# A change to a kernel

A Trainium2 kernel in raw Bass. Each change is traced through the code before it is run; then its result is given, and at the end why.

## The inputs

From the reference program:

~~~python
kernel_name = 'mk_decoder_postln_d1_seqx_r8_d9b96c'
~~~

The reference program's inputs, by name, type and shape:

~~~text
x: float32 [1, 1024, 128]
ctx_1024: float32 [1, 6404, 128]
L0_attn_U: float32 [128, 32]
L0_xattn_Wq: float32 [128, 128]
L0_xattn_bq: float32 [128]
L0_xattn_Wk: float32 [128, 128]
L0_xattn_bk: float32 [128]
L0_xattn_Wv: float32 [128, 128]
L0_xattn_bv: float32 [128]
L0_xattn_Wo: float32 [128, 128]
L0_xattn_bo: float32 [128]
L0_ffn_clip_x: float32 [1]
L0_ffn_clip_down: float32 [1]
L0_ffn_w_gate: float32 [352, 128]
L0_ffn_w_up: float32 [352, 128]
L0_ffn_w_down: float32 [128, 352]
~~~

## The kernel

This version passes the check below. Parts that the changes do not touch are left out, as marked.

~~~python
import math
from contextlib import ExitStack
import concourse.bass as bass
from concourse import mybir
F32 = mybir.dt.float32
BF16 = mybir.dt.bfloat16
I32 = mybir.dt.int32
ALU = mybir.AluOpType
ACT = mybir.ActivationFunctionType
AX = mybir.AxisListType
P = 128
D = 128
R = 32
T = 1024
TQ = T // P
HQ = 512
S = 6404
NT = -(-S // P)
LAST = S - (NT - 1) * P
CT = 3
NC = NT // CT
CK = CT * P
H = 16
DH = D // H
G = 4
NG = H // G
R2 = 2
G2 = G // R2
KR = 59
W2 = P // R2
K_LOAD = 16 * 3 * R2
Q_LOAD = 16 * 4 * R2
BU = 3
KS = 4
BPC = CT * G // BU
NP = 8
VPC = 4
AHEAD = 5
V_AHEAD = 2 * VPC
DVE_ROWS = 5
PHASES = NG * (T // HQ)
LAST_UNITS = (CT - 1) * G + 1
LAST_BPC = LAST_UNITS // BU
BPP = (NC - 1) * BPC + LAST_BPC
BLOCKS = PHASES * BPP
I = 352
IT = -(-I // P)
ISPANS = [(P, 0, 2), (I - 2 * P, 2, 3)]
EPS = 1e-5
QMAX = 127.0
ROUND = 1.5 * 2.0 ** 23
SCORE_LIMIT = 60.0
SCALE = float(DH) ** -0.5
LOG2E = math.log2(math.e)
QSCALE = SCALE * LOG2E
EW = 512
EH = EW // 2
E_BLOCK = BPC - 2
E_UNITS = NC - 2
EXP2_LEAD = 0x3aae0400
EXP2 = [753.2197875976562, 522.0919799804688, 180.93934631347656,
        41.8090705871582, 7.287810325622559]
E_MIN = -116.0
E_STEPS = 12
E_TAKEN = 4
assert NT == NC * CT and 2 * BPC == NP and NC % KS == 1 and NG % KS == 0 and LAST <= P // G
assert LAST_UNITS % BU == 0 and LAST_BPC == 3 and BLOCKS % NP == 0
def decoder_layer(nc, x, ctx_in, U, Wq, bq, Wk, bk, Wv, bv, Wo, bo, clip_x, clip_down,
                  w_gate, w_up, w_down, out, score_limit=SCORE_LIMIT):
    stack = ExitStack()
    with stack:
        def sb(name, shape, dt=F32):
            return stack.enter_context(nc.sbuf_tensor(name, shape, dt))
        def sem(name):
            return stack.enter_context(nc.semaphore(name))
        k_parts_dram = nc.dram_tensor("k_parts_dram", [NC, 3, P, CK], BF16, kind="Internal")
        q_parts_dram = nc.dram_tensor("q_parts_dram", [2, 3, P, HQ], BF16, kind="Internal")
        shift_dram = nc.dram_tensor("shift_dram", [2, NG, 3, G, HQ], BF16, kind="Internal")
        ps = stack.enter_context(nc.psum_tensor("ps", [P, 8, 512], F32))
        ACC = [6, 7]
# ... lines 81 to 122 left out
        bias_turned = sb("bias_turned", [2, D])
        k_parts = sb("k_parts", [P, 4, 3, CK], BF16)
        q_parts = sb("q_parts", [P, 2, 3, HQ], BF16)
        qf = sb("qf", [P, 2, HQ])
        qr = sb("qr", [P, 2, HQ])
        k_abs = sb("k_abs", [P, NC])
        q_abs = sb("q_abs", [P, 2])
        kq_max = sb("kq_max", [P, 3])
# ... lines 131 to 135 left out
        v_op = sb("v_op", [P, 2, CT, G * (DH + 1)])
        probs = sb("probs", [P, NP, BU, 512])
        e_t = sb("e_t", [P, EW])
        e_f = sb("e_f", [P, EW])
        e_u = sb("e_u", [P, EW])
        e_pow = sb("e_pow", [P, EW], I32)
        acc_sb = sb("acc_sb", [P, HQ])
        acc_t = sb("acc_t", [P, HQ // R, R])
        att_rden = sb("att_rden", [P, HQ // R])
        att_rows = sb("att_rows", [P, HQ])
# ... lines 146 to 166 left out
        act_s = sb("act_s", [P, 8])
        gu_s = sb("gu_s", [P, 2, IT])
        xq_t = sb("xq_t", [P, T], BF16)
        probs_flat = probs.rearrange("p n u t -> p (n u t)")
        attn_e = probs_flat[:, (NP * BU * 512 - TQ * T):].rearrange("p (j t) -> p j t", j=TQ)
        kr = probs[:, 0].rearrange("p u t -> p (u t)").rearrange("p (k t) -> p k t", k=4)
        hq = k_parts.rearrange("p a b c -> p (a b c)")[:, 0:IT * T].rearrange("p (i t) -> p i t", i=IT)
# ... lines 174 to 193 left out
        k_loaded = [sem(f"k_loaded{i}") for i in range(KS)]
        q_loaded = [sem("q_loaded0"), sem("q_loaded1")]
        v_staged = sem("v_staged")
        scores_done, probs_ready, values_done = sem("scores_done"), sem("probs_ready"), sem("values_done")
        acc_step, e_step, e_probs = sem("acc_step"), sem("e_step"), sem("e_probs")
        e_pow_ready = sem("e_pow_ready")
        att_ready, o_written = sem("att_ready"), sem("o_written")
        g_k_loaded, g_q_loaded = sem("g_k_loaded"), sem("g_q_loaded")
        g_scores_done, g_max_taken = sem("g_scores_done"), sem("g_max_taken")
# ... lines 203 to 205 left out
        class Chain:
            def __init__(self, engine, semaphore):
                self.engine, self.semaphore, self.count = engine, semaphore, 0
            def step(self, instruction):
                self.count += 1
                instruction.then_inc(self.semaphore, 1)
                self.engine.wait_ge(self.semaphore, self.count)
        x_rows = x.rearrange("a (p j) d -> (a p) j d", j=TQ)
        out_rows = out.rearrange("a (p j) d -> (a p) j d", j=TQ)
        ctx_flat = ctx_in.rearrange("a s d -> (a s) d")
        ctx_rows = ctx_flat[0:(NT - 1) * P, :].rearrange("(p j) d -> p j d", j=NT - 1)
        def row_bc(ap):
            v = ap.rearrange("(a n) -> a n", a=1)
            return bass.AP(v.tensor, v.offset, [[0, P], [1, ap.shape[0]]])
        def e_count(ph, c):
            return ph * E_UNITS + max(c - 1, 0) + 1
        def e_low(ap):
            return ap.bitcast(mybir.dt.int16).rearrange("p (t w) -> p t w", w=2)[:, :, 0]
        block = stack.enter_context(nc.Block())
        def load_k(sp, slot, chunk, group, signal, counter=None, count=None):
            src = k_parts_dram[chunk, 0, group, :]
            rows = P // (NG * R2)
            starts = [[sp.snap(src.offset + n * (P * CK) + r * (rows * CK)) for r in range(R2)]
                      for n in range(3)]
            if counter is not None:
                sp.wait_ge(counter, count)
            for r in range(R2):
                for part, (a, copies) in enumerate(((0, 3), (24, 3), (48, 1))):
                    sp.dma_start(k_op[W2 * r + a:W2 * r + a + DH * copies, slot, :, :
                                      ].rearrange("p i t -> p (i t)"),
                                 bass.AP(src.tensor, starts[part][r],
                                         [[G2 * CK, DH], [0, copies], [1, G2 * CK]])
                                 ).then_inc(signal, 16)
        def load_q(sp, slot, half, group_rows, group, signal, counter=None, count=None):
            src = q_parts_dram[half, 0, group_rows, :]
            rows = P // (NG * R2)
# ... lines 242 to 314 left out
            def load_ctx(c0, k):
                sp.dma_start(ctx_nat[:, k % 4], ctx_rows[:, bass.ds((c0 + k) * CT, CT), :]
                             ).then_inc(ctx_loaded[k % 4], 16)
            def store_k(c0, k):
                sp.wait_ge(k_parts_ready, c0 + (k + 1))
                sp.dma_start(k_parts_dram[c0 + k].rearrange("a p t -> p a t"), k_parts[:, k % 4]
                             ).then_inc(k_parts_written[k % 4], 16)
# ... lines 322 to 374 left out
            def all_written():
                for slot in range(4):
                    sp.wait_ge(k_parts_written[slot], 16 * len(range(slot, NC, 4)))
# ... lines 378 to 389 left out
                def load(slot, before, chunk, group):
                    load_k(sp, slot, chunk, slice(32 * group, 32 * group + 32), k_loaded[slot],
                           scores_done, before + AHEAD)
# ... lines 393 to 413 left out
        def _(pool):
# ... lines 415 to 435 left out
            def third_part(c0, k):
                pool.wait_ge(k_mid_ready, c0 + (k + 1))
                pool.tensor_tensor(k_parts[:, k % 4, 2, :], kr[:, k % 4, :], k_parts[:, k % 4, 1, :],
                                   ALU.subtract).then_inc(k_parts_ready, 1)
# ... lines 440 to 462 left out
            pool.tensor_tensor(
                x1_bo[:], x1[:],
                bass.AP(bo_bc[:].tensor, bo_bc[:].offset, [list(bo_bc[:].ap[0]), [0, TQ], [1, D]]),
                ALU.add).then_inc(x1_bo_ready, 1)
            def stage(slot, m, tile, head):
                pool.wait_ge(v_ready, NC + 1)
                pool.wait_ge(values_done, m * VPC + VPC)
                pool.tensor_copy(
                    v_op[:, slot].rearrange("p j (h d) -> p j h d", h=G),
                    v_all[:, bass.ds(tile, CT), head:head + G, :]).then_inc(v_staged, 1)
            def powers(ph, c):
                pool.wait_ge(e_step, E_STEPS * (e_count(ph, c) - 1) + 2)
                pool.tensor_scalar(e_pow[:], e_low(e_t[:]), float(2 ** 23), float(EXP2_LEAD),
                                   ALU.mult, ALU.add).then_inc(e_pow_ready, 1)
            for ph in range(PHASES):
                for c in range(NC):
                    m = ph * NC + c
                    stage(m % 2, m, c * CT, ph % NG * G)
                    if c != 1 and c < NC - 1:
                        powers(ph, c)
        @block.scalar
        def _(act):
            chain = Chain(act, act_step)
# ... lines 486 to 493 left out
            act.activation(y_sq[:], y_rhs[0:R, :], ACT.Square).then_inc(act_setup, 1)
            def turn_ctx(c0, k, first):
                act.wait_ge(ctx_turned, c0 + (k + 1))
                if not (first and k < 2):
                    act.wait_ge(v_projected, c0 + (k - 1))
                act.activation(ctx_t[:, k % 2, :], ps[:, k % 2, 0:CK], ACT.Copy).then_inc(ctx_t_ready, 1)
            def whole(c0, k, first):
                act.wait_ge(k_projected, c0 + (k + 1))
                if not (first and k < 2):
                    act.wait_ge(k_r_ready, c0 + (k - 1))
                act.activation(kf[:, k % 2, :], ps[:, 2 + k % 2, 0:CK], ACT.Identity,
                               bias=bias_cols[:, 0:1]).then_inc(kf_ready, 1)
            def first_part(c0, k, first):
                if not first:
                    act.wait_ge(k_parts_written[k % 4], c0 * 4 + 16 * (k // 4))
                act.wait_ge(kf_ready, c0 + (k + 1))
                act.activation(k_parts[:, k % 4, 0, :], kf[:, k % 2, :], ACT.Copy
                               ).then_inc(k_hi_ready, 1)
            def second_part(c0, k):
                act.wait_ge(k_r_ready, c0 + (k + 1))
                act.activation(k_parts[:, k % 4, 1, :], kr[:, k % 4, :], ACT.Copy
                               ).then_inc(k_mid_ready, 1)
            def prepare(c0, k, first, fresh):
                if not fresh or k >= 1:
                    if first and k == 1:
                        act.wait_ge(dve_setup, V_BIAS)
                    whole(c0, k - 1, first)
                turn_ctx(c0, k, first)
                if not fresh or k >= 1:
                    first_part(c0, k - 1, first)
                if not fresh or k >= 2:
                    second_part(c0, k - 2)
# ... lines 526 to 549 left out
            for half in range(2):
                act.wait_ge(pe_setup, SETUP_Q + half)
                chain.step(act.activation(qf[:, half, :], ps[:, 6 + half, :], ACT.Identity,
                                          bias=bias_cols[:, 1:2], scale=QSCALE))
                act.activation(q_parts[:, half, 0, :], qf[:, half, :], ACT.Copy).then_inc(act_setup, 1)
            with act.Fori(2, NC // 4) as r:
                for k in range(4):
# ... lines 557 to 563 left out
            act.wait_ge(k_parts_ready, NC)
            def exponentials(b, count, columns=BU * 512):
                act.wait_ge(scores_done, count)
                bank = BU * (b % 2)
                act.activation(probs[:, b % NP].rearrange("p u t -> p (u t)")[:, 0:columns],
                               ps[:, bank:bank + BU, :].rearrange("p u t -> p (u t)")[:, 0:columns],
                               ACT.Exp, scale=1.0 / LOG2E).then_inc(probs_ready, 1)
            def shared(s):
                return BU * 512 - EW if s == E_BLOCK else BU * 512
            for ph in range(PHASES):
                f = ph * BPP
                for s in range(BPC):
                    exponentials(f + s, f + (s + 1 + AHEAD), shared(s))
                for s in range(BPC, 2 * BPC):
                    exponentials(f + s, f + (s + 1 + AHEAD))
                with act.Fori(0, E_UNITS // 2) as r:
                    for s in range(2 * BPC, 4 * BPC):
                        exponentials(f + s, r * (2 * BPC) + (f + s + 1 + AHEAD), shared(s % BPC))
                for s in range((NC - 1) * BPC, BPP):
                    exponentials(f + s, f + (s + 1 + AHEAD))
            act.wait_ge(pe_tail, TAIL_ATT_T)
            act.activation(o_t[32 * (NG - 1):P, HQ:T], ps[32 * (NG - 1):P, 1, :], ACT.Copy
                           ).then_inc(act_tail, 1)
            act.preload_act_table(ACT.Sqrt)
            def norm(signal, target):
                act.wait_ge(dve_tail, signal)
                for j in range(DVE_ROWS, TQ):
                    last = act.activation(target[:, j, :], res[:, j, :], ACT.Identity,
                                          scale=rstd[:, j:j + 1], bias=shift[:, j:j + 1])
                return last
# ... lines 594 to 617 left out
        def spread(dve, js):
            for j in js:
                last = dve.bn_stats(stats[:, j, :], res[:, j, :])
            return last
        def moments(dve):
            for j in range(TQ):
                last = dve.bn_aggr(mean_var[:, j, :], stats[:, j, :])
            return last
        def normalise(dve, target, js):
            for j in js:
                last = dve.tensor_scalar(target[:, j, :], res[:, j, :], mean_var[:, j, 0:1],
                                         rstd[:, j:j + 1], ALU.subtract, ALU.mult)
            return last
        @block.vector
        def _(dve):
# ... lines 633 to 672 left out
            def ffn_weights():
                dve.wait_ge(ffn_w_loaded, FFN_LOADS)
                for rows, a, b in ISPANS:
                    dve.tensor_reduce(w_gu_max[0:rows, :, a:b], w_gu[0:rows, :, a:b, :], AX.X, ALU.max,
                                      apply_absolute_value=True)
                chain.step(dve.tensor_reduce(w_dn_s[:, 0:1], w_dn[:], AX.X, ALU.max,
                                             apply_absolute_value=True))
                for rows, a, b in ISPANS:
                    dve.tensor_scalar(w_gu_scale[0:rows, :, a:b], w_gu_max[0:rows, :, a:b], 1.0 / QMAX,
                                      None, ALU.mult)
                chain.step(dve.tensor_scalar(w_dn_s[:, 1:2], w_dn_s[:, 0:1], 1.0 / QMAX, None, ALU.mult))
                for rows, a, b in ISPANS:
                    dve.reciprocal(w_gu_inv[0:rows, :, a:b], w_gu_scale[0:rows, :, a:b])
                chain.step(dve.reciprocal(w_dn_s[:, 2:3], w_dn_s[:, 1:2]))
                each = [(w_gu[0:rows, n, i, :], w_gu_inv[0:rows, n, i:i + 1], w_gu_q[0:rows, n, i, :])
                        for rows, a, b in ISPANS for i in range(a, b) for n in range(2)]
                each.append((w_dn[:], w_dn_s[:, 2:3], w_dn_q[:]))
                for w, inv, _ in each:
                    last = dve.tensor_scalar(w, w, inv, QMAX, ALU.mult, ALU.min)
                chain.step(last)
                for w, _, _ in each:
                    last = dve.tensor_scalar(w, w, -QMAX - 1.0, ROUND, ALU.max, ALU.add)
                chain.step(last)
                for w, _, q in each:
                    last = dve.tensor_scalar(q, w, ROUND, None, ALU.subtract)
                dve.tensor_scalar(dn_diag[:], ident[:], w_dn_s[:, 1:2], None, ALU.mult)
                chain.step(last)
            ffn_weights()
            chain.step(dve.memset(gmax[:], 0.0))
            dve.wait_ge(attn_e_ready, TQ)
            chain.step(dve.reciprocal(attn_rden[:], attn_den[:]))
            dve.wait_ge(pe_setup, SETUP_OT)
            for j in range(TQ):
# ... lines 706 to 735 left out
            def largest():
                dve.wait_ge(k_abs_ready, NC)
                dve.tensor_reduce(kq_max[:, 0:1], k_abs[:], AX.X, ALU.max)
                chain.step(dve.tensor_reduce(kq_max[:, 1:2], q_abs[:], AX.X, ALU.max))
                dve.tensor_tensor(kq_max[:, 2:3], kq_max[:, 0:1], kq_max[:, 1:2], ALU.mult
                                  ).then_inc(dve_setup, 1)
# ... lines 742 to 753 left out
            dve.tensor_tensor(v_all[:, NT - 1].rearrange("p (g k) d -> p g k d", k=G),
                              v_all[:, NT - 1].rearrange("p (g k) d -> p g k d", k=G),
                              bass.AP(last_rows[:].tensor, last_rows[:].offset,
                                      [list(last_rows[:].ap[0]), [0, NG], [1, G], [0, DH + 1]]),
                              ALU.mult).then_inc(v_ready, 1)
            def add_acc(ph):
                dve.wait_ge(values_done, V_AHEAD + VPC * NC * (ph + 1))
                acc_chain.step(dve.tensor_copy(acc_sb[:], ps[:, ACC[0], :]))
                acc_chain.step(dve.tensor_tensor(acc_sb[:], acc_sb[:], ps[:, ACC[1], :], ALU.add))
            acc_chain = Chain(dve, acc_step)
            halves = (slice(0, EH), slice(EH, EW))
            def take(ph, c):
                block = ph * BPP + c * BPC + E_BLOCK
                bank = BU * (block % 2) + BU - 1
                done = E_STEPS * (e_count(ph, c) - 1)
                dve.wait_ge(scores_done, block + 1 + AHEAD)
                for cols in halves:
                    score = ps[:, bank, 512 - EW + cols.start:512 - EW + cols.stop]
                    dve.tensor_scalar(e_t[:, cols], score, E_MIN, ROUND, ALU.max, ALU.add
                                      ).then_inc(e_step, 1)
                for n, cols in enumerate(halves):
                    score = ps[:, bank, 512 - EW + cols.start:512 - EW + cols.stop]
                    dve.wait_ge(e_step, done + n + 1)
                    dve.scalar_tensor_tensor(out=e_f[:, cols], in0=score, scalar=E_MIN,
                                             in1=e_low(e_t[:, cols]), op0=ALU.max, op1=ALU.subtract
                                             ).then_inc(e_step, 1)
            def power(ph, c):
                block = ph * BPP + c * BPC + E_BLOCK
                done = E_STEPS * (e_count(ph, c) - 1)
                for i, a in enumerate(reversed(EXP2[1:])):
                    u = e_f if i == 0 else e_u
                    for n, cols in enumerate(halves):
                        dve.wait_ge(e_step, done + 2 + 2 * i + n + 1)
                        dve.scalar_tensor_tensor(out=e_u[:, cols], in0=u[:, cols], scalar=a,
                                                 in1=e_f[:, cols], op0=ALU.add, op1=ALU.mult
                                                 ).then_inc(e_step, 1)
                for n, cols in enumerate(halves):
                    dve.wait_ge(e_step, done + E_STEPS - 2 + n + 1)
                    dve.wait_ge(e_pow_ready, e_count(ph, c))
                    dve.scalar_tensor_tensor(
                        out=probs[:, block % NP, BU - 1, 512 - EW + cols.start:512 - EW + cols.stop],
                        in0=e_u[:, cols], scalar=EXP2[0], in1=e_pow[:, cols].bitcast(F32),
                        op0=ALU.add, op1=ALU.mult).then_inc(e_probs, 1)
            def turn_acc():
                acc_chain.step(dve.transpose(acc_t[:].rearrange("p n d -> p (n d)"), acc_sb[:]))
                acc_chain.step(dve.reciprocal(att_rden[:], acc_t[:, :, DH]))
                acc_chain.step(dve.tensor_tensor(
                    acc_t[:, :, 0:DH], acc_t[:, :, 0:DH],
                    bass.AP(att_rden[:].tensor, att_rden[:].offset,
                            [list(att_rden[:].ap[0]), [1, HQ // R], [0, DH]]), ALU.mult))
            for ph in range(PHASES):
                take(ph, 0)
                if ph:
                    add_acc(ph - 1)
                power(ph, 0)
                if ph:
                    turn_acc()
                    if ph > 1:
                        dve.wait_ge(o_written, 16 * G * (ph - 1))
                    dve.transpose(att_rows[:], acc_t[:].rearrange("p n d -> p (n d)")).then_inc(att_ready, 1)
                for c in range(2, NC - 1):
                    take(ph, c)
                    power(ph, c)
            dve.wait_ge(x1_bo_ready, 1)
            for b in range(2):
                dve.wait_ge(pe_tail, TAIL_WO[b])
# ... lines 820 to 846 left out
            def norm(std, target):
                dve.wait_ge(act_tail, std)
                chain.step(dve.reciprocal(rstd[:], rstd[:]))
                dve.scalar_tensor_tensor(out=shift[:], in0=mean_var[:, :, 0], scalar=-1.0, in1=rstd[:],
                                         op0=ALU.mult, op1=ALU.mult).then_inc(dve_tail, 1)
                normalise(dve, target, range(DVE_ROWS)).then_inc(dve_tail, 1)
# ... lines 853 to 855 left out
            def global_scale(column, signal):
                dve.wait_ge(pe_tail, signal)
                dve.tensor_reduce(gmax_row[:, column:column + 1], ps[0:1, 2, 0:P], AX.X, ALU.max
                                  ).then_inc(dve_tail, 1)
                dve.wait_ge(pe_tail, signal + 1)
                chain.step(dve.tensor_scalar(act_s[:, 2 * column:2 * column + 1], ps[:, 2, P:P + 1],
                                             sig[:, column:column + 1], None, ALU.mult))
                dve.reciprocal(act_s[:, 2 * column + 1:2 * column + 2],
                               act_s[:, 2 * column:2 * column + 1]).then_inc(dve_tail, 1)
# ... lines 865 to 917 left out
        def _(pe):
# ... lines 919 to 931 left out
            def turn(c0, k, first):
                pe.wait_ge(ctx_loaded[k % 4], c0 * 4 + 16)
                if not (first and k < 2):
                    pe.wait_ge(ctx_t_ready, c0 + (k - 1))
                for j in range(CT):
                    last = pe.transpose(ps[:, k % 2, P * j:P * j + P], ctx_nat[:, k % 4, j, :], ident[:])
                last.then_inc(ctx_turned, 1)
            def project(c0, k, first):
                pe.wait_ge(ctx_t_ready, c0 + (k + 1))
                if not (first and k < 2):
                    pe.wait_ge(kf_ready, c0 + (k - 1))
                    pe.wait_ge(v_ready, c0 + (k - 1))
                pe.matmul(ps[:, 2 + k % 2, 0:CK], wk_turned[:], ctx_t[:, k % 2, :],
                          start=True, stop=True).then_inc(k_projected, 1)
                for j in range(CT):
                    last = pe.matmul(ps[:, 4 + k % 2, P * j:P * j + P],
                                     ctx_t[:, k % 2, P * j:P * j + P], wv_sb[:], start=True, stop=True)
                last.then_inc(v_projected, 1)
            def prepare(c0, k):
                turn(c0, k, False)
                project(c0, k - 1, False)
# ... lines 953 to 971 left out
            def attend(j):
                pe.wait_ge(attn_e_ready, j + 1)
                for b in range(2):
                    last = pe.matmul(ps[:, 4 + b, :], x_nat[:, j, :], attn_e[:, j, HQ * b:HQ * b + HQ],
                                     start=(j == 0), stop=(j == TQ - 1), skip_group_check=True)
                if j == TQ - 1:
                    last.then_inc(attn_o_done, 1)
# ... lines 979 to 1034 left out
            def score(kslot, q, bank, j, k, a):
                i, r = divmod(k, R2)
                return pe.matmul(ps[a:a + P // G, bank, :],
                                 k_op[W2 * r:W2 * r + KR, kslot, i, P * j + a:P * j + a + P // G],
                                 q_op[W2 * r:W2 * r + KR, q, i, :], start=True, stop=True,
                                 skip_group_check=True)
            def scores(kslot, q, ph, last_chunk, s):
                banks = [BU * ((ph * BPP + s) % 2) + u for u in range(BU)]
                packed = last_chunk and s == LAST_BPC - 1
                if packed:
                    for k in range(0, G, R2):
                        score(kslot, q, banks[BU - 1], CT - 1, k, P // G * k)
                for u in range(BU - packed):
                    j, k = divmod(s * BU + u, G)
                    for a in range(0, P, P // G):
                        last = score(kslot, q, banks[u], j, k, a)
                if packed:
                    for k in range(1, G, R2):
                        last = score(kslot, q, banks[BU - 1], CT - 1, k, P // G * k)
                last.then_inc(scores_done, 1)
            def values(slot, first_block, j, last_chunk, count=1, first=False, a=0, b=HQ):
                packed = last_chunk and j == CT - 1
                for k in range(G):
                    block, u = divmod(j * G + (0 if packed else k), BU)
                    for h in range(R2):
                        if packed and h != k // G2:
                            continue
                        last = pe.matmul(ps[32 * k:32 * k + DH + 1, ACC[h], a:b],
                                         v_op[W2 * h:W2 * h + W2, slot, j, (DH + 1) * k:(DH + 1) * (k + 1)],
                                         probs[W2 * h:W2 * h + W2, (first_block + block) % NP, u, a:b],
                                         start=first, stop=True, skip_group_check=True)
                last.then_inc(values_done, count)
            def chunk(ph, c, i=None, reach=0):
                m = ph * NC + c
                q = ph % 2
                f = ph * BPP + c * BPC
                def at(count, step):
                    return count if i is None else pe.to_reg(i * (reach * step) + count)
                def wait(signal, count):
                    if i is not None:
                        pe.wait_ge(consts_ready, 1)
                    pe.wait_ge(signal, count)
                for s in range(LAST_BPC if c == NC - 1 else BPC):
                    if s == 0 and c:
                        wait(e_step, at(E_STEPS * (e_count(ph, c - 1) - 1) + E_TAKEN,
                                        E_STEPS))
                    wait(probs_ready, at(f + s + 1, BPC))
                    scores(m % KS, q, ph, c == NC - 1, s)
                    if s == 2 and m + 1 < PHASES * NC:
                        wait(k_loaded[(m + 1) % KS], at(K_LOAD * ((m + 1) // KS + 1), K_LOAD // KS))
                    if m == 0:
                        continue
                    slot = 1 - m % 2
                    if s == 0:
                        wait(v_staged, at(m, 1))
                    if c == 0:
                        if s < CT:
                            values(slot, f - LAST_BPC, s, True, count=2 if s == 1 else 1)
                    elif c == NC - 1:
                        if s == 2:
                            pe.wait_ge(e_probs, 2 * e_count(ph, c - 1))
                        values(slot, f - BPC, s, False, count=2 if s == 1 else 1)
                    elif s == 0:
                        if c == 1 and ph:
                            pe.wait_ge(acc_step, ACC_STEPS * (ph - 1) + 2)
                        values(slot, f - BPC, 0, False, first=c == 1)
                    elif s == 3:
                        wait(e_probs, at(2 * e_count(ph, c - 1), 2))
                        values(slot, f - BPC, 2, False)
                    else:
                        values(slot, f - BPC, 1, False, a=(s - 1) * (HQ // 2), b=s * (HQ // 2))
            pe.wait_ge(k_loaded[0], K_LOAD)
            for ph in range(PHASES):
                pe.wait_ge(q_loaded[ph % 2], Q_LOAD * (ph // 2 + 1))
                chunk(ph, 0)
                chunk(ph, 1)
                with pe.Fori(0, (NC - 5) // KS) as i:
                    for c in range(2, 2 + KS):
                        chunk(ph, c, i, KS)
                for c in range(NC - 3, NC):
                    chunk(ph, c)
            def project_out(half):
                for st in range(4):
                    j = 4 * half + st
                    last = pe.matmul(ps[:, WO_BANKS[half], P * st:P * st + P],
                                     o_t[:, P * j:P * j + P], wo_sb[:], start=True, stop=True)
                last.then_inc(pe_tail, 1)
            pe.wait_ge(o_written, 16 * G * NG)
            pe.wait_ge(probs_ready, BLOCKS + 1)
            project_out(0)
            pe.wait_ge(v_staged, PHASES * NC)
            for j in range(CT):
                pe.wait_ge(probs_ready, BLOCKS + min(j + 1, 2))
                values((PHASES * NC - 1) % 2, BLOCKS - LAST_BPC, j, True, count=2 if j == 1 else 1)
            pe.wait_ge(acc_step, LAST_ACC)
            for j in range(4):
                last = pe.transpose(ps[:, 0, P * j:P * j + P], acc_sb[:, P * j:P * j + P], ident[:])
# ... lines 1132 to 1158 left out
            def spread_max(column, at, first):
                pe.wait_ge(dve_tail, at)
                pe.transpose(ps[0:1, 2, 0:P], gmax[:, column:column + 1], ident[:]).then_inc(pe_tail, 1)
                pe.wait_ge(dve_tail, at + 1)
                pe.matmul(ps[:, 2, P:P + 1], ones_row[:], gmax_row[:, first:first + 1], start=True,
                          stop=True).then_inc(pe_tail, 1)
# ... lines 1165 to 1186 left out
W_LOADS = 16 * 6
FFN_LOADS = 16 * 7
SETUP_XT, SETUP_YT, SETUP_BIAS, SETUP_NROW, SETUP_NCOL, SETUP_OT, SETUP_X1T = 1, 2, 3, 4, 5, 6, 7
SETUP_Q = 8
SETUP_BOUND = 10
ACC_STEPS = 5
LAST_ACC = ACC_STEPS * (PHASES - 1) + 2
V_XT, V_Y, V_BIAS, V_YL, V_NROW, V_NORMS, V_RES, V_VAR, V_X1, V_KQ = 1, 2, 3, 4, 5, 6, 7, 8, 9, 10
ACT_SIG, ACT_OT, ACT_STD1, ACT_X1T, ACT_Q = 2, 3, 4, 5, 6
TAIL_WO, TAIL_ACC_T, TAIL_ATT_T = (1, 6), 2, 5
TAIL_DN_BC, TAIL_W_T, TAIL_MAX2, TAIL_GU, TAIL_MAX3, TAIL_DOWN = 3, 4, 7, 9, 15, 17
WO_BANKS = [2, 6]
TAIL_VAR2, TAIL_NORM2, TAIL_X2, TAIL_GM2, TAIL_S2, TAIL_XQ = 4, 7, 8, 9, 11, 12
TAIL_GU_FREE = 12
TAIL_GM3, TAIL_S3, TAIL_HQ, TAIL_VAR3, TAIL_NORM3, TAIL_OUT = 16, 18, 19, 22, 23, 24
ACT_STD2, ACT_X2, ACT_XR, ACT_SILU, ACT_HR, ACT_STD3, ACT_OUT = 2, 3, 4, 5, 8, 10, 11
_INS = ['x', 'ctx_1024', 'L0_attn_U', 'L0_xattn_Wq', 'L0_xattn_bq', 'L0_xattn_Wk', 'L0_xattn_bk',
        'L0_xattn_Wv', 'L0_xattn_bv', 'L0_xattn_Wo', 'L0_xattn_bo', 'L0_ffn_clip_x',
        'L0_ffn_clip_down', 'L0_ffn_w_gate', 'L0_ffn_w_up', 'L0_ffn_w_down']
def kernel(**inputs):
# ... lines 1207 to 1212 left out
    for name in _INS:
        a = _np.ascontiguousarray(inputs[name])
        arrays[f"in_{name}_dram"] = a
        args.append(nc.dram_tensor(f"in_{name}_dram", a.shape, _mybir.dt.from_np(a.dtype),
                                   kind="ExternalInput").ap())
    args.append(nc.dram_tensor("out_0_dram", (1, T, D), F32, kind="ExternalOutput").ap())
# ... lines 1219 to 1222 left out
~~~

## The check

Each version is built for the chip and then run in the instruction-level simulator with its race detector on. The run must end, and the outputs must be finite and agree with the reference within bounds. A version can fail by a data race, a semaphore race, a deadlock, NaN or inf, wrong values, a read of memory that it has not written, or a refusal by the build. The simulator fills memory that was never written with NaN and refuses most reads of bytes that still belong to an earlier tile.

## Change 1, to the kernel above

~~~diff
--- before.py
+++ after.py
@@ -55,15 +55,20 @@
 QSCALE = SCALE * LOG2E
 EW = 512
 EH = EW // 2
-E_BLOCK = BPC - 2
-E_UNITS = NC - 2
-EXP2_LEAD = 0x3aae0400
-EXP2 = [753.2197875976562, 522.0919799804688, 180.93934631347656,
-        41.8090705871582, 7.287810325622559]
+E_LOOP = 4
+E_TURN = ((0, 2), (1, 1), (2, 0), (2, 3), (3, 2))
+E_FIRST = 2
+E_AT = ([(0, 0)] + [(c + k, t) for c in range(E_FIRST, NC - 3, E_LOOP) for k, t in E_TURN] +
+        [(NC - 3, 2), (NC - 2, 1), (NC - 1, 0)])
+E_UNITS = len(E_AT)
+EXP2_OFF = 2
+EXP2_LEAD = 0x3a8bec00 - EXP2_OFF * 2 ** 23
+EXP2 = [9.525652885437012, 28.199888229370117, 45.54460906982422, 132.23011779785156]
 E_MIN = -116.0
-E_STEPS = 12
-E_TAKEN = 4
+E_STEPS = 4
+E_AHEAD = 2
 assert NT == NC * CT and 2 * BPC == NP and NC % KS == 1 and NG % KS == 0 and LAST <= P // G
+assert E_LOOP == KS and E_FIRST == 2
 assert LAST_UNITS % BU == 0 and LAST_BPC == 3 and BLOCKS % NP == 0
 def decoder_layer(nc, x, ctx_in, U, Wq, bq, Wk, bk, Wv, bv, Wo, bo, clip_x, clip_down,
                   w_gate, w_up, w_down, out, score_limit=SCORE_LIMIT):
@@ -123,8 +128,7 @@
         bias_turned = sb("bias_turned", [2, D])
         k_parts = sb("k_parts", [P, 4, 3, CK], BF16)
         q_parts = sb("q_parts", [P, 2, 3, HQ], BF16)
-        qf = sb("qf", [P, 2, HQ])
-        qr = sb("qr", [P, 2, HQ])
+        q_work = sb("q_work", [P, 4, HQ])
         k_abs = sb("k_abs", [P, NC])
         q_abs = sb("q_abs", [P, 2])
         kq_max = sb("kq_max", [P, 3])
@@ -136,9 +140,9 @@
         v_op = sb("v_op", [P, 2, CT, G * (DH + 1)])
         probs = sb("probs", [P, NP, BU, 512])
         e_t = sb("e_t", [P, EW])
-        e_f = sb("e_f", [P, EW])
-        e_u = sb("e_u", [P, EW])
-        e_pow = sb("e_pow", [P, EW], I32)
+        e_f0 = sb("e_f", [P, EW])
+        e_u0 = sb("e_u", [P, EW])
+        e_pow0 = sb("e_pow", [P, EW], I32)
         acc_sb = sb("acc_sb", [P, HQ])
         acc_t = sb("acc_t", [P, HQ // R, R])
         att_rden = sb("att_rden", [P, HQ // R])
@@ -167,6 +171,10 @@
         act_s = sb("act_s", [P, 8])
         gu_s = sb("gu_s", [P, 2, IT])
         xq_t = sb("xq_t", [P, T], BF16)
+        qf, qr = q_work[:, 0:2, :], q_work[:, 2:4, :]
+        e_f = [e_f0[:], q_work[:, 0, :]]
+        e_u = [e_u0[:], q_work[:, 1, :]]
+        e_pow = [e_pow0[:], q_work[:, 2, :].bitcast(I32)]
         probs_flat = probs.rearrange("p n u t -> p (n u t)")
         attn_e = probs_flat[:, (NP * BU * 512 - TQ * T):].rearrange("p (j t) -> p j t", j=TQ)
         kr = probs[:, 0].rearrange("p u t -> p (u t)").rearrange("p (k t) -> p k t", k=4)
@@ -196,7 +204,8 @@
         v_staged = sem("v_staged")
         scores_done, probs_ready, values_done = sem("scores_done"), sem("probs_ready"), sem("values_done")
         acc_step, e_step, e_probs = sem("acc_step"), sem("e_step"), sem("e_probs")
-        e_pow_ready = sem("e_pow_ready")
+        e_rounded, e_taken = sem("e_rounded"), sem("e_taken")
+        e_pow_ready, e_square_ready = sem("e_pow_ready"), sem("e_square_ready")
         att_ready, o_written = sem("att_ready"), sem("o_written")
         g_k_loaded, g_q_loaded = sem("g_k_loaded"), sem("g_q_loaded")
         g_scores_done, g_max_taken = sem("g_scores_done"), sem("g_max_taken")
@@ -217,8 +226,8 @@
         def row_bc(ap):
             v = ap.rearrange("(a n) -> a n", a=1)
             return bass.AP(v.tensor, v.offset, [[0, P], [1, ap.shape[0]]])
-        def e_count(ph, c):
-            return ph * E_UNITS + max(c - 1, 0) + 1
+        def e_count(ph, c, t):
+            return ph * E_UNITS + sum(at <= (c, t) for at in E_AT)
         def e_low(ap):
             return ap.bitcast(mybir.dt.int16).rearrange("p (t w) -> p t w", w=2)[:, :, 0]
         block = stack.enter_context(nc.Block())
@@ -470,16 +479,26 @@
                 pool.tensor_copy(
                     v_op[:, slot].rearrange("p j (h d) -> p j h d", h=G),
                     v_all[:, bass.ds(tile, CT), head:head + G, :]).then_inc(v_staged, 1)
-            def powers(ph, c):
-                pool.wait_ge(e_step, E_STEPS * (e_count(ph, c) - 1) + 2)
-                pool.tensor_scalar(e_pow[:], e_low(e_t[:]), float(2 ** 23), float(EXP2_LEAD),
+            def powers(ph, c, t):
+                n = e_count(ph, c, t)
+                f, u, pow2 = e_f[n % 2], e_u[n % 2], e_pow[n % 2]
+                if n > 2:
+                    pool.wait_ge(e_probs, E_AHEAD + 2 * (n - 2))
+                pool.wait_ge(e_rounded, 2 * n)
+                pool.tensor_scalar(pow2, e_low(e_t[:]), float(2 ** 23), float(EXP2_LEAD),
                                    ALU.mult, ALU.add).then_inc(e_pow_ready, 1)
+                pool.wait_ge(e_taken, 2 * n)
+                pool.tensor_scalar(u, f, EXP2[0], None, ALU.add).then_inc(e_square_ready, 1)
+                pool.wait_ge(e_square_ready, 2 * n - 1)
+                pool.tensor_tensor(u, u, f, ALU.mult).then_inc(e_square_ready, 1)
             for ph in range(PHASES):
                 for c in range(NC):
                     m = ph * NC + c
-                    stage(m % 2, m, c * CT, ph % NG * G)
-                    if c != 1 and c < NC - 1:
-                        powers(ph, c)
+                    for t in range(BPC):
+                        if t == 2:
+                            stage(m % 2, m, c * CT, ph % NG * G)
+                        if (c, t) in E_AT:
+                            powers(ph, c, t)
         @block.scalar
         def _(act):
             chain = Chain(act, act_step)
@@ -568,19 +587,20 @@
                 act.activation(probs[:, b % NP].rearrange("p u t -> p (u t)")[:, 0:columns],
                                ps[:, bank:bank + BU, :].rearrange("p u t -> p (u t)")[:, 0:columns],
                                ACT.Exp, scale=1.0 / LOG2E).then_inc(probs_ready, 1)
-            def shared(s):
-                return BU * 512 - EW if s == E_BLOCK else BU * 512
+            def chunk(ph, c, i=None):
+                f = ph * BPP + c * BPC
+                for t in range(LAST_BPC if c == NC - 1 else BPC):
+                    count = f + t + 1 + AHEAD
+                    exponentials(f + t, count if i is None else i * (E_LOOP * BPC) + count,
+                                 BU * 512 - EW if (c, t) in E_AT else BU * 512)
             for ph in range(PHASES):
-                f = ph * BPP
-                for s in range(BPC):
-                    exponentials(f + s, f + (s + 1 + AHEAD), shared(s))
-                for s in range(BPC, 2 * BPC):
-                    exponentials(f + s, f + (s + 1 + AHEAD))
-                with act.Fori(0, E_UNITS // 2) as r:
-                    for s in range(2 * BPC, 4 * BPC):
-                        exponentials(f + s, r * (2 * BPC) + (f + s + 1 + AHEAD), shared(s % BPC))
-                for s in range((NC - 1) * BPC, BPP):
-                    exponentials(f + s, f + (s + 1 + AHEAD))
+                for c in range(E_FIRST):
+                    chunk(ph, c)
+                with act.Fori(0, (NC - 3 - E_FIRST) // E_LOOP) as i:
+                    for c in range(E_FIRST, E_FIRST + E_LOOP):
+                        chunk(ph, c, i)
+                for c in range(NC - 3, NC):
+                    chunk(ph, c)
             act.wait_ge(pe_tail, TAIL_ATT_T)
             act.activation(o_t[32 * (NG - 1):P, HQ:T], ps[32 * (NG - 1):P, 1, :], ACT.Copy
                            ).then_inc(act_tail, 1)
@@ -699,6 +719,7 @@
                 chain.step(last)
             ffn_weights()
             chain.step(dve.memset(gmax[:], 0.0))
+            dve.sem_inc(e_probs, E_AHEAD)
             dve.wait_ge(attn_e_ready, TQ)
             chain.step(dve.reciprocal(attn_rden[:], attn_den[:]))
             dve.wait_ge(pe_setup, SETUP_OT)
@@ -762,38 +783,45 @@
                 acc_chain.step(dve.tensor_tensor(acc_sb[:], acc_sb[:], ps[:, ACC[1], :], ALU.add))
             acc_chain = Chain(dve, acc_step)
             halves = (slice(0, EH), slice(EH, EW))
-            def take(ph, c):
-                block = ph * BPP + c * BPC + E_BLOCK
+            def take(ph, c, t):
+                n = e_count(ph, c, t)
+                block = ph * BPP + c * BPC + t
                 bank = BU * (block % 2) + BU - 1
-                done = E_STEPS * (e_count(ph, c) - 1)
+                f = e_f[n % 2]
+                if n > 1:
+                    dve.wait_ge(e_pow_ready, n - 1)
                 dve.wait_ge(scores_done, block + 1 + AHEAD)
                 for cols in halves:
-                    score = ps[:, bank, 512 - EW + cols.start:512 - EW + cols.stop]
-                    dve.tensor_scalar(e_t[:, cols], score, E_MIN, ROUND, ALU.max, ALU.add
-                                      ).then_inc(e_step, 1)
-                for n, cols in enumerate(halves):
-                    score = ps[:, bank, 512 - EW + cols.start:512 - EW + cols.stop]
-                    dve.wait_ge(e_step, done + n + 1)
-                    dve.scalar_tensor_tensor(out=e_f[:, cols], in0=score, scalar=E_MIN,
+                    dve.tensor_scalar(e_t[:, cols], ps[:, bank, cols], E_MIN, ROUND + EXP2_OFF,
+                                      ALU.max, ALU.add).then_inc(e_rounded, 1)
+                for i, cols in enumerate(halves):
+                    dve.wait_ge(e_rounded, 2 * (n - 1) + i + 1)
+                    dve.scalar_tensor_tensor(out=f[:, cols], in0=ps[:, bank, cols], scalar=E_MIN,
                                              in1=e_low(e_t[:, cols]), op0=ALU.max, op1=ALU.subtract
+                                             ).then_inc(e_taken, 1)
+            def cube(ph, c, t):
+                n = e_count(ph, c, t)
+                f, u = e_f[n % 2], e_u[n % 2]
+                dve.wait_ge(e_square_ready, 2 * n)
+                for cols in halves:
+                    dve.scalar_tensor_tensor(out=f[:, cols], in0=u[:, cols], scalar=EXP2[2],
+                                             in1=f[:, cols], op0=ALU.add, op1=ALU.mult
                                              ).then_inc(e_step, 1)
-            def power(ph, c):
-                block = ph * BPP + c * BPC + E_BLOCK
-                done = E_STEPS * (e_count(ph, c) - 1)
-                for i, a in enumerate(reversed(EXP2[1:])):
-                    u = e_f if i == 0 else e_u
-                    for n, cols in enumerate(halves):
-                        dve.wait_ge(e_step, done + 2 + 2 * i + n + 1)
-                        dve.scalar_tensor_tensor(out=e_u[:, cols], in0=u[:, cols], scalar=a,
-                                                 in1=e_f[:, cols], op0=ALU.add, op1=ALU.mult
-                                                 ).then_inc(e_step, 1)
-                for n, cols in enumerate(halves):
-                    dve.wait_ge(e_step, done + E_STEPS - 2 + n + 1)
-                    dve.wait_ge(e_pow_ready, e_count(ph, c))
-                    dve.scalar_tensor_tensor(
-                        out=probs[:, block % NP, BU - 1, 512 - EW + cols.start:512 - EW + cols.stop],
-                        in0=e_u[:, cols], scalar=EXP2[0], in1=e_pow[:, cols].bitcast(F32),
-                        op0=ALU.add, op1=ALU.mult).then_inc(e_probs, 1)
+            def power(ph, c, t):
+                n = e_count(ph, c, t)
+                f, u, pow2 = e_f[n % 2], e_u[n % 2], e_pow[n % 2]
+                block = ph * BPP + c * BPC + t
+                done = E_STEPS * (n - 1)
+                for i, cols in enumerate(halves):
+                    dve.wait_ge(e_step, done + i + 1)
+                    dve.scalar_tensor_tensor(out=f[:, cols], in0=f[:, cols], scalar=EXP2[3],
+                                             in1=pow2[:, cols].bitcast(F32), op0=ALU.add, op1=ALU.mult
+                                             ).then_inc(e_step, 1)
+                for i, cols in enumerate(halves):
+                    dve.wait_ge(e_step, done + 2 + i + 1)
+                    dve.scalar_tensor_tensor(out=probs[:, block % NP, BU - 1, cols], in0=u[:, cols],
+                                             scalar=EXP2[1], in1=f[:, cols], op0=ALU.add, op1=ALU.mult
+                                             ).then_inc(e_probs, 1)
             def turn_acc():
                 acc_chain.step(dve.transpose(acc_t[:].rearrange("p n d -> p (n d)"), acc_sb[:]))
                 acc_chain.step(dve.reciprocal(att_rden[:], acc_t[:, :, DH]))
@@ -802,18 +830,23 @@
                     bass.AP(att_rden[:].tensor, att_rden[:].offset,
                             [list(att_rden[:].ap[0]), [1, HQ // R], [0, DH]]), ALU.mult))
             for ph in range(PHASES):
-                take(ph, 0)
-                if ph:
-                    add_acc(ph - 1)
-                power(ph, 0)
-                if ph:
-                    turn_acc()
-                    if ph > 1:
-                        dve.wait_ge(o_written, 16 * G * (ph - 1))
-                    dve.transpose(att_rows[:], acc_t[:].rearrange("p n d -> p (n d)")).then_inc(att_ready, 1)
-                for c in range(2, NC - 1):
-                    take(ph, c)
-                    power(ph, c)
+                for n, at in enumerate(E_AT):
+                    take(ph, *at)
+                    if n > 1:
+                        power(ph, *E_AT[n - 1])
+                    elif n == 0 and ph:
+                        power(ph - 1, *E_AT[-1])
+                    cube(ph, *at)
+                    if n == 0:
+                        power(ph, *at)
+                        if ph:
+                            add_acc(ph - 1)
+                            turn_acc()
+                            if ph > 1:
+                                dve.wait_ge(o_written, 16 * G * (ph - 1))
+                            dve.transpose(att_rows[:], acc_t[:].rearrange("p n d -> p (n d)")
+                                          ).then_inc(att_ready, 1)
+            power(PHASES - 1, *E_AT[-1])
             dve.wait_ge(x1_bo_ready, 1)
             for b in range(2):
                 dve.wait_ge(pe_tail, TAIL_WO[b])
@@ -1064,45 +1097,59 @@
                                          probs[W2 * h:W2 * h + W2, (first_block + block) % NP, u, a:b],
                                          start=first, stop=True, skip_group_check=True)
                 last.then_inc(values_done, count)
-            def chunk(ph, c, i=None, reach=0):
+            def chunk(ph, c, i=None):
                 m = ph * NC + c
                 q = ph % 2
                 f = ph * BPP + c * BPC
                 def at(count, step):
-                    return count if i is None else pe.to_reg(i * (reach * step) + count)
+                    return count if i is None else pe.to_reg(i * step + count)
                 def wait(signal, count):
                     if i is not None:
                         pe.wait_ge(consts_ready, 1)
                     pe.wait_ge(signal, count)
+                def wait_unit(signal, ahead, ph_u, c_u, t):
+                    turn = 0 if i is None else 1
+                    if (c_u + turn * E_LOOP, t) in E_AT:
+                        n = e_count(ph_u, c_u + turn * E_LOOP, t) - turn * len(E_TURN)
+                        wait(signal, at(ahead + 2 * n, 2 * len(E_TURN)))
+                def made(back, j, a=0, b=HQ, count=1, first=False):
+                    ph_v, c_v = (ph, c - back) if c >= back else (ph - 1, c - back + NC)
+                    if ph_v < 0:
+                        return
+                    if j == 0:
+                        wait(v_staged, at(m - back + 1, KS))
+                    if a == 0:
+                        for t in range(BPC):
+                            if (t * BU + BU - 1) // G == j:
+                                wait_unit(e_probs, E_AHEAD, ph_v, c_v, t)
+                    values((m - back) % 2, ph_v * BPP + c_v * BPC, j, c_v == NC - 1, count, first, a, b)
                 for s in range(LAST_BPC if c == NC - 1 else BPC):
-                    if s == 0 and c:
-                        wait(e_step, at(E_STEPS * (e_count(ph, c - 1) - 1) + E_TAKEN,
-                                        E_STEPS))
-                    wait(probs_ready, at(f + s + 1, BPC))
+                    if c or s >= 2:
+                        wait_unit(e_taken, 0, ph, *((c, s - 2) if s >= 2 else (c - 1, s + 2)))
+                    elif ph:
+                        wait_unit(e_taken, 0, ph - 1, NC - 1, s + 1)
+                    wait(probs_ready, at(f + s + 1, KS * BPC))
                     scores(m % KS, q, ph, c == NC - 1, s)
                     if s == 2 and m + 1 < PHASES * NC:
-                        wait(k_loaded[(m + 1) % KS], at(K_LOAD * ((m + 1) // KS + 1), K_LOAD // KS))
-                    if m == 0:
-                        continue
-                    slot = 1 - m % 2
-                    if s == 0:
-                        wait(v_staged, at(m, 1))
+                        wait(k_loaded[(m + 1) % KS], at(K_LOAD * ((m + 1) // KS + 1), K_LOAD))
                     if c == 0:
-                        if s < CT:
-                            values(slot, f - LAST_BPC, s, True, count=2 if s == 1 else 1)
-                    elif c == NC - 1:
-                        if s == 2:
-                            pe.wait_ge(e_probs, 2 * e_count(ph, c - 1))
-                        values(slot, f - BPC, s, False, count=2 if s == 1 else 1)
+                        if s < 2:
+                            made(2, s + 1, count=2 - s)
+                        else:
+                            made(1, s - 2, count=s - 1)
+                    elif c == 1 and s < 2:
+                        if s == 0:
+                            made(2, 2)
                     elif s == 0:
+                        made(2, 1, a=HQ // 2)
+                    elif s == 1:
+                        made(2, 2)
+                    elif s == 2:
                         if c == 1 and ph:
                             pe.wait_ge(acc_step, ACC_STEPS * (ph - 1) + 2)
-                        values(slot, f - BPC, 0, False, first=c == 1)
-                    elif s == 3:
-                        wait(e_probs, at(2 * e_count(ph, c - 1), 2))
-                        values(slot, f - BPC, 2, False)
+                        made(1, 0, first=c == 1)
                     else:
-                        values(slot, f - BPC, 1, False, a=(s - 1) * (HQ // 2), b=s * (HQ // 2))
+                        made(1, 1, b=HQ // 2)
             pe.wait_ge(k_loaded[0], K_LOAD)
             for ph in range(PHASES):
                 pe.wait_ge(q_loaded[ph % 2], Q_LOAD * (ph // 2 + 1))
@@ -1110,7 +1157,7 @@
                 chunk(ph, 1)
                 with pe.Fori(0, (NC - 5) // KS) as i:
                     for c in range(2, 2 + KS):
-                        chunk(ph, c, i, KS)
+                        chunk(ph, c, i)
                 for c in range(NC - 3, NC):
                     chunk(ph, c)
             def project_out(half):
@@ -1119,13 +1166,17 @@
                     last = pe.matmul(ps[:, WO_BANKS[half], P * st:P * st + P],
                                      o_t[:, P * j:P * j + P], wo_sb[:], start=True, stop=True)
                 last.then_inc(pe_tail, 1)
+            last_m = PHASES * NC - 1
+            for j in range(1, CT):
+                values((last_m - 1) % 2, BLOCKS - LAST_BPC - BPC, j, False, count=3 - j)
             pe.wait_ge(o_written, 16 * G * NG)
             pe.wait_ge(probs_ready, BLOCKS + 1)
             project_out(0)
             pe.wait_ge(v_staged, PHASES * NC)
+            pe.wait_ge(e_probs, E_AHEAD + 2 * E_UNITS * PHASES)
             for j in range(CT):
                 pe.wait_ge(probs_ready, BLOCKS + min(j + 1, 2))
-                values((PHASES * NC - 1) % 2, BLOCKS - LAST_BPC, j, True, count=2 if j == 1 else 1)
+                values(last_m % 2, BLOCKS - LAST_BPC, j, True, count=2 if j == 1 else 1)
             pe.wait_ge(acc_step, LAST_ACC)
             for j in range(4):
                 last = pe.transpose(ps[:, 0, P * j:P * j + P], acc_sb[:, P * j:P * j + P], ident[:])
~~~

### Trace

**Step 1. Inventory, in diff order.**
- Constants: `E_AT`, `E_UNITS`, `E_STEPS = 4`, `E_AHEAD = 2`, and a factored `EXP2` with `EXP2_OFF`.
- `q_work` replaces `qf`/`qr`; `e_f`, `e_u`, `e_pow` become pairs, the second members aliasing `q_work`.
- Semaphores `e_rounded`, `e_taken`, `e_square_ready` are new. `e_count` takes t.
- Pool: `powers` adds the square; `stage` moves to t == 2.
- ACT: loops by chunk, shortening blocks in `E_AT`.
- DVE: `sem_inc(e_probs, 2)`; `take`, `cube`, `power` pipelined one unit apart.
- PE: `wait_unit`, `made`, values up to two chunks late; a new tail for the second-last chunk.

**Step 2. Sizes.** NT = 51, NC = 17, BPC = 4, LAST_BPC = 3, BPP = 67, PHASES = 8, BLOCKS = 536. `E_AT` is (0,0), then (2,2),(3,1),(4,0),(4,3),(5,2) and the same from 6 and 10, then (14,2),(15,1),(16,0): 19 units. `q_work` holds four rows of 512, exactly the removed total, so space is unchanged.

**Step 3. Is the new polynomial right?** With `ROUND + EXP2_OFF`, e_low is n+2 and f lies near -2. At f = -2, f²+9.526f+28.2 = 13.15 and (f²+9.526f+45.54)f+132.23 = 71.24; the product is 936.7. The lead 0x3a8bec00 is about 1.0675e-3, giving 1.000. The offset 2·2^23 cancels. At n = -116 the exponent field is still 1. The values agree.

**Step 4. Do the aliases collide with setup?** `take` for n = 1 writes `q_work[:, 0, :]` after `scores_done`. Those scores follow `q_loaded`, whose data came from `q_parts`, made from qf and qr. The pool's writes follow `e_rounded` and `e_taken`. Some setup readers (the q_abs part) are in left-out lines; nothing printed shows a conflict.

**Step 5. Do DVE and Pool share buffers safely?** e_t is rewritten after `wait_ge(e_pow_ready, n - 1)`; DVE's own earlier read is covered by `cube` waiting on the square, which followed e_taken. u and pow2 of n-2 are released by `wait_ge(e_probs, E_AHEAD + 2 * (n - 2))`. The square waits for 2n-1, then cube for 2n, so f is overwritten only after Pool has read it. cube feeds power through e_step done+1, +2, and power's halves through done+3, +4. These are closed.

**Step 6. Are score banks released?** Block b reuses the banks of b-2. s = 2 asks for (c,0), s = 0 for (c-1,2), s = 1 for (c-1,3); at c = 0 the previous chunk has three blocks, so (16, s+1) is right. In the PE loop, c = 2, s = 0 tests (5,2): n = 6-5 = 1 at i = 0 and 6 at i = 1. With c = 3, s = 0 it tests (6,2): n = 2, which is (2,2). At c = 14 the direct form finds (13,2). The counts match.

**Step 7. Do the e_probs waits in the loop match?** Chunk 2, j = 2 is consumed at c = 4, s = 1: (6,2) gives n = 2, wait 2+4 = 6, unit (2,2) finished. At c = 2 the vacuous (4,3) gives n = 0 and wait 2, met by `sem_inc`. (4,0) is consumed at c = 5, s = 2. These are sound.

**Step 8. Can values_done or slots go wrong?** An ordinary chunk adds 1+1+1+1. Chunk 15 adds 1, then 2 and 1 in the next phase; chunk 16 adds 1, 2, 1. Stage m wants 4m+4, meaning chunk m-2 is complete, which comes by chunk m, s = 1. For probs, block (m,1) is scored after j = 1 of m-2, and (m,2) after j = 2, so ACT's overwrite is behind the reads; the Trainium skill's TensorE page says matmuls complete in program order. ACC is restarted at c = 1, s = 2 after acc_step, while add_acc needs only c = 1, s = 0.

**Step 9. Can the one-unit lag deadlock?** Power of (15,1) follows take(16,0), and scores (16,0) are issued before the next phase wants (15,1). Power of (16,0) follows take of the next (0,0), scored before c = 0, s = 2 needs it. Unit (2,2) is needed at c = 4, s = 1, after (3,1) was scored. Pool runs powers(16,0) before stage 16, and that needs, besides take(16,0), only unit (14,2). No cycle appears.

**Step 10. Does the tail have the waits `made` carries?** The new tail is

`for j in range(1, CT): values((last_m - 1) % 2, BLOCKS - LAST_BPC - BPC, j, False, count=3 - j)`

It calls `values` directly, with no wait before it. Its first block is 529, chunk 15 of phase 7. For j = 1, k = 1, `divmod(5, 3)` gives block 1, u = 2: probs slot 530 % 8 = 2, bank row 2. (15,1) is in `E_AT`, so that row is written by DVE's `power(7, 15, 1)`, which increments e_probs; ACT skips it.

**Step 11. Does an earlier wait cover it?** Unit (15,1) of the last phase is n = 151, complete at e_probs 2+302 = 304. In chunk 16, s = 0 runs `made(2, 1, a=HQ // 2)`, no wait; s = 1 runs `made(2, 2)` for chunk 14, waiting for (14,2), n = 150, value 302; s = 2 runs `made(1, 0)` for t = 0, not a unit. The e_taken wait at s = 2 is for (16,0), n = 152. DVE executes `take(16,0)` first and `power(15,1)` afterwards, so that wait gives no order. probs_ready comes from ACT, which waits only on scores_done. The last v_staged wait passed concerns stage 15. Pool's powers(16,0) wait reaches only 302.

**Step 12. Does a later wait help?** `pe.wait_ge(e_probs, E_AHEAD + 2 * E_UNITS * PHASES)` stands after these matmuls, after project_out(0). In other phases, c = 0, s = 0 uses `made(2, 1, count=2)` with a = 0 and waits for (15,1); the tail alone lacks it. The engines are independent streams ordered only by semaphores, as the Trainium skill's architecture page says, so PE's read and DVE's write of probs slot 2, u = 2 are unordered.

**Step 13. Weighing.** Arithmetic, bank reuse, steady-state waits and slot recycling hold. The missing order is structural on every schedule, though the values may come out right if DVE happens to be quick. The race detector should be the first to object: a data race on `probs` between the tail's j = 1 matmul and `power(7, 15, 1)`.

Verdict before the run: it fails with a data race (chance of passing: 7 in 100).

### Result

The version failed with a data race.

~~~text
RaceCondition: Single-core race (core 0)
WRITE(probs) without proper synchronization with prior op READ(probs) which is PE instruction #10784, but this WRITE is only synchronized with PE instructions through #10733.
Prior Instruction I-15431 :  PE Matmult out=[dt.float32@ps_set+134144:[[4096, 9], [1, 512]]] in=[dt.float32@probs_set+4096:[[12288, 64], [1, 512]], dt.float32@v_op_set+45:[[216, 64], [1, 9]]] start_tensor_calc=False stop_tensor_calc=True tile_size=(64, 32) tile_position=(0, 32) 
Current Instruction I-8020 : DVE TensorScalarPtr wait:S[e_step]>=603 out=[dt.float32@probs_set+4096:[[12288, 128], [1, 256]]] in=[dt.float32@q_work_set+512:[[2048, 128], [1, 256]], 28.199888229370117, dt.float32@q_work_set:[[2048, 128], [1, 256]]] op0=AluOpType.add reverse0=False op1=AluOpType.mult reverse1=False apply_transpose=False is_tensor_scalar_addr=False is_scalar_tensor_tensor=True is_tensor_tensor_scan=False negate_second_output=False  update:S[e_probs]++1
~~~

## Trying a fix

Steps 10 to 12 found this fault. The PE read at `probs_set+4096` (slot 2, row 2) is the tail's j = 1, k = 1 matmul. The DVE write, waiting for `e_step` 603, is the first half of `power(7, 15, 1)`, n = 151. The tail needs an `e_probs` wait for 304.

~~~diff
--- before.py
+++ after.py
@@ -1168,4 +1168,5 @@
                 last.then_inc(pe_tail, 1)
             last_m = PHASES * NC - 1
+            pe.wait_ge(e_probs, E_AHEAD + 2 * (E_UNITS * PHASES - 1))
             for j in range(1, CT):
                 values((last_m - 1) % 2, BLOCKS - LAST_BPC - BPC, j, False, count=3 - j)
~~~

The count is 2 + 2 * 151 = 304, so both halves of unit 151 land before the tail reads them. The later increments of unit 152 follow on DVE, so they do not race with the wait. `power(7, 15, 1)` comes after `take(7, 16, 0)`, whose scores PE has already issued, so no cycle forms. The later wait for 306 still covers the last unit. A second fault, hidden in the left-out tail or in the numerical bounds, remains the risk. Chance of passing: 88 in 100.

The patched version passed the check.

The run confirms that a wait for 304 orders the pair and that no second fault appears within the check; the patched version was not run on a chip. The patch cures the fault. The matmuls of j = 1, k = 0 read only a row that ACT writes, yet now wait for DVE as well, as they do under `made`. No other printed drain call lacks its `e_probs` wait.

## Why change 1 failed

Engines are ordered only by semaphores; the Trainium skill's architecture page gives this rule. Before the change this chunk was consumed inside chunk 16. Its only row written by DVE was in block 2, read at j = 2, and `pe.wait_ge(e_probs, 2 * e_count(ph, c - 1))` stood before that read. Without the patch, a chip could multiply stale block 522 values there (not run).

The trace in hindsight. Steps 10 to 12 decided it, and they hold: `It calls values directly, with no wait before it`, then a unit whose completion no wait of PE reached. The failing result settles that no left-out line orders this pair. The patched version, which adds one wait, bears out within the check step 9's finding of no deadlock and step 3's arithmetic. Step 4 leaned on left-out setup readers of `q_work`; step 8 leaned on the unseen initial increment of `values_done` by `V_AHEAD`.

To carry over. When a software pipeline is made one stage deeper, compare each drain call after the loop with the in-loop helper it bypasses, and count every producer semaphore that the helper waited on for the last units.
